# A change to a kernel

A Trainium2 kernel in Tile for eight cores. Each change is traced through the code before it is run; then its result is given, and at the end why.

## The inputs

From the reference program:

~~~python
kernel_name = 'mk_seq_preln_d1_jaxref_r4_55715e'
~~~

The reference program's inputs, by name, type and shape, before any split over the cores:

~~~text
L0_attn_x: bfloat16 [16, 512, 256]
L0_attn_ln0_w: bfloat16 [256]
L0_attn_ln0_b: bfloat16 [256]
L0_attn_ln1_w: bfloat16 [4, 256]
L0_attn_ln1_b: bfloat16 [4, 256]
L0_attn_ln2_w: bfloat16 [4, 256]
L0_attn_ln2_b: bfloat16 [4, 256]
L0_attn_time_decay: bfloat16 [4, 256]
L0_attn_time_first: bfloat16 [4, 256]
L0_attn_tmk: bfloat16 [4, 256]
L0_attn_tmv: bfloat16 [4, 256]
L0_attn_tmr: bfloat16 [4, 256]
L0_attn_Wk: bfloat16 [4, 256, 256]
L0_attn_Wv: bfloat16 [4, 256, 256]
L0_attn_Wr: bfloat16 [4, 256, 256]
L0_attn_Wo: bfloat16 [4, 256, 256]
L0_attn_cmk: bfloat16 [4, 256]
L0_attn_cmr: bfloat16 [4, 256]
L0_attn_Wck: bfloat16 [4, 1024, 256]
L0_attn_Wcv: bfloat16 [4, 256, 1024]
L0_attn_Wcr: bfloat16 [4, 256, 256]
L0_ffn_Wc: bfloat16 [256, 32, 4]
L0_ffn_bc: bfloat16 [32, 4]
L0_ffn_W1: bfloat16 [32, 4, 256, 32]
L0_ffn_b1: bfloat16 [32, 4, 32]
L0_ffn_W2: bfloat16 [32, 4, 256, 32]
L0_ffn_b2: bfloat16 [32, 4, 256]
~~~

## The kernel

This version passes the check below.

~~~python
from concourse import mybir
import concourse.bass as bass
F32 = mybir.dt.float32
BF = mybir.dt.bfloat16
F16 = mybir.dt.float16
A = mybir.AluOpType
AF = mybir.ActivationFunctionType
L, T, C, FF, NB = 4, 512, 256, 1024, 2
EPS = 1e-5
P0 = -12000.0
BIG = 1e30
LN16 = 2.772588722239781
RMIN = -36.0
def input_shard_spec():
    return {"L0_attn_x": (("core_a", "core_b", "hbm"), None, None)}
def kernel(tc, ins, outs):
    from contextlib import ExitStack
    with ExitStack() as st:
        _build(tc, ins, outs, st)
def _build(tc, ins, outs, st):
    nc = tc.nc
    v, g, s, pe = nc.vector, nc.gpsimd, nc.scalar, nc.tensor
    out = outs[0]
    ins = {k: a[tuple(slice(None) for _ in a.shape)] for k, a in ins.items()}
    out = out[:, :, :]
    X = {k[len("L0_attn_"):]: a for k, a in ins.items() if k.startswith("L0_attn_")}
    M = {k[len("L0_ffn_"):]: a for k, a in ins.items() if k.startswith("L0_ffn_")}
    cst = st.enter_context(tc.sbuf_pool(name="cst", bufs=1))
    wk = st.enter_context(tc.sbuf_pool(name="wk", bufs=2))
    psA = st.enter_context(tc.psum_pool(name="psA", bufs=4))
    psF = st.enter_context(tc.psum_pool(name="psF", bufs=4))
    def pa(dt=F32, name="pa"):
        return psA.tile([128, 512 if dt is F32 else 1024], dt, name=name, tag="pa")
    def pf(dt=F32, name="pf"):
        return psF.tile([128, 512 if dt is F32 else 1024], dt, name=name, tag="pf")
    s.preload_act_table_set("natural_log_exp_and_others")
    x0 = [cst.tile([128, 4, C], BF, name=f"x0_{b}") for b in range(NB)]
    lnw0 = cst.tile([128, C], BF, name="lnw0")
    lnb0 = cst.tile([128, C], BF, name="lnb0")
    PN = ["ln1_w", "ln1_b", "ln2_w", "ln2_b", "time_decay", "time_first", "tmk", "tmv", "tmr", "cmk", "cmr"]
    prow = cst.tile([44, C], BF, name="prow")
    WS = {"Wk": (256, 256), "Wv": (256, 256), "Wr": (256, 256), "Wo": (256, 256), "Wck": (1024, 256),
          "Wcr": (256, 256), "Wcv": (256, 1024)}
    MIXN = {"Wk": "tmk", "Wv": "tmv", "Wr": "tmr", "Wcr": "cmr"}
    W, FT = {}, {}
    def load_w(n, l):
        rows, cols = WS[n]
        t = wk.tile([128, cols // 128, rows], BF, name="w" + n, tag="raw" if n in MIXN else "w" + n,
                    bufs=4 if n in MIXN else 2)
        W[n, l] = t
        nc.sync.dma_start_transpose(out=t[:], in_=X[n][l])
    for b in range(NB):
        nc.sync.dma_start(out=x0[b][:], in_=X["x"][b].rearrange("(i p) c -> p i c", p=128))
        if b == 0:
            for i, n in enumerate(PN):
                nc.scalar.dma_start(out=prow[4 * i:4 * i + 4, :], in_=X[n])
            nc.scalar.dma_start(out=lnw0[:], in_=X["ln0_w"].partition_broadcast(128))
            nc.scalar.dma_start(out=lnb0[:], in_=X["ln0_b"].partition_broadcast(128))
            for n in ("Wk", "Wv", "Wr"):
                load_w(n, 0)
    for n in ("Wo", "Wcr", "Wck", "Wcv"):
        load_w(n, 0)
    def w_(n, l, kt, lo, hi):
        return W[n, l][:, kt, lo:hi]
    def fold(n, l, engs):
        ft_ = "fA" if n in ("Wk", "Wv") else "fB"
        if n in ("Wk", "Wr"):
            FT[ft_] = wk.tile([128, 2, 2, 2, 256], F16, name=ft_, tag=ft_, bufs=2)
        t = FT[ft_][:, 0 if n in ("Wk", "Wr") else 1]
        raw = W[n, l]
        k = 0
        for ab, pr_ in ((0, par), (1, par1m)):
            for ct in range(2):
                e = engs[k % len(engs)]
                k += 1
                sc = pr_(MIXN[n], l, ct)
                if e is s:
                    s.activation(t[:, ab, ct, :], raw[:, ct, :], AF.Copy, scale=sc)
                else:
                    e.tensor_scalar(t[:, ab, ct, :], raw[:, ct, :], sc, 0.0, A.mult, A.add)
        W[n, l] = t
    w1 = cst.tile([128, 2, 128, 32], BF, name="w1")
    w2t = cst.tile([128, 32, 256], BF, name="w2t")
    wc = cst.tile([128, 2, 128], BF, name="wc")
    b2n = cst.tile([128, 256], BF, name="b2n")
    b2p = cst.tile([128, 8, 32], BF, name="b2p")
    LB = cst.tile([3, 128], BF, name="LB")
    RT = cst.tile([3, 512], BF, name="RT")
    b1n = cst.tile([32, 128], BF, name="b1n")
    b1T = cst.tile([128, 32], F32, name="b1T")
    B1X = cst.tile([128, 32, 4, 16], BF, name="B1X")
    def moe_loads():
        for dh in range(2):
            nc.sync.dma_start(out=w1[:, dh], in_=M["W1"].rearrange("e s (p h) f -> h p (e s) f", h=2)[dh])
        nc.sync.dma_start(out=wc[:], in_=M["Wc"].rearrange("(h p) e s -> p h (e s)", p=128))
        nc.sync.dma_start(out=b2n[:], in_=M["b2"].rearrange("e s d -> (e s) d"))
        nc.sync.dma_start(out=b1n[:], in_=M["b1"].rearrange("e s f -> (e s f)").rearrange("(j q) -> j q", q=128))
        g.tensor_copy(b2p[:], b2n[:].rearrange("p (q k) -> p k q", k=8))
    def moe_w2(q):
        w2 = wk.tile([128, 8, 8, 32], BF, name="w2", tag="yi", bufs=1)
        for e4 in range(4):
            nc.sync.dma_start(out=w2[32 * e4:32 * e4 + 32],
                              in_=M["W2"][8 * q:8 * q + 8].rearrange("e s (p h) f -> s p e h f", h=8)[e4])
        v.transpose(w2t[:, q * 8:q * 8 + 8, :].rearrange("p a b -> p (a b)"), w2[:].rearrange("p a b c -> p (a b c)"))
    def moe_consts():
        tief = wk.tile([1, 512], F32, name="tief", tag="yi", bufs=1)
        tieh = wk.tile([1, 512], BF, name="tieh", tag="ga", bufs=2)
        tiel = wk.tile([1, 512], BF, name="tiel", tag="gb", bufs=2)
        g.memset(LB[:], 1.0)
        nc.sync.dma_start(out=LB[0:1], in_=M["bc"].rearrange("e s -> (e s)").unsqueeze(0))
        g.iota(tief[:].rearrange("p (a b) -> p a b", b=32), pattern=[[0, 16], [1, 32]], base=0, channel_multiplier=0,
               allow_small_or_imprecise_dtypes=True)
        g.tensor_scalar(tief[:], tief[:], 1e-6 / 31.0, 0.0, A.mult, A.add)
        g.tensor_copy(tieh[:], tief[:])
        g.tensor_tensor(tiel[:], tief[:], tieh[:], A.subtract)
        g.memset(RT[:], 1.0)
        nc.sync.dma_start(out=RT[1:2], in_=tieh[:])
        nc.sync.dma_start(out=RT[2:3], in_=tiel[:])
        b1p = pf(BF)
        pe.transpose(b1p[:, 0:32], b1n[:], idb[0:32, 0:32])
        v.tensor_copy(b1T[:], b1p[:, 0:32])
        gneg = cst.tile([128, 4], F32, name="gneg")
        g.tensor_scalar(gneg[:], gm[:], BIG, -BIG, A.mult, A.add)
        for e in range(4):
            bq = cst.tile([128, 32], F32, name="bq", tag=f"bq{e}")
            g.tensor_scalar(bq[:], b1T[:], gm[:, e:e + 1], gneg[:, e:e + 1], A.mult, A.add)
            g.tensor_copy(B1X[:, :, e, :], bq[:].unsqueeze(2).to_broadcast([128, 32, 16]))
    def ident(dt, val, name):
        t = cst.tile([128, 128], dt, name=name)
        g.memset(t[:], 0.0)
        g.affine_select(out=t[:], in_=t[:], compare_op=A.not_equal, fill=val, base=0, pattern=[[-1, 128]],
                        channel_multiplier=1)
        return t
    idb = ident(BF, 1.0, "idb")
    idp = ident(F16, 1.0, "idp")
    idn = ident(F16, -1.0, "idn")
    gm = cst.tile([128, 4], F32, name="gm")
    g.memset(gm[:], 1.0)
    g.affine_select(out=gm[:], in_=gm[:], compare_op=A.is_ge, fill=0.0, base=0, pattern=[[-32, 4]], channel_multiplier=1)
    g.affine_select(out=gm[:], in_=gm[:], compare_op=A.is_ge, fill=0.0, base=31, pattern=[[32, 4]], channel_multiplier=-1)
    ln16 = cst.tile([128, 1], F32, name="ln16")
    g.memset(ln16[:], LN16)
    one = cst.tile([128, 1], F32, name="one")
    g.memset(one[:], 1.0)
    epsc = cst.tile([128, 1], F32, name="epsc")
    g.memset(epsc[:], EPS)
    rmn = cst.tile([128, 1], F32, name="rmn")
    g.memset(rmn[:], -RMIN)
    pps = pf(BF)
    for ct in range(2):
        pe.transpose(pps[:, ct * 64:ct * 64 + 44], prow[:, ct * 128:ct * 128 + 128], idb[0:44, 0:44])
    prm = cst.tile([128, 2, 44], F32, name="prm")
    v.tensor_copy(prm[:], pps[:, 0:128].rearrange("p (a b) -> p a b", b=64)[:, :, 0:44])
    def par(n, l, ct):
        i = PN.index(n) * 4 + l
        return prm[:, ct, i:i + 1]
    prm2 = cst.tile([128, 2, 20], F32, name="prm2")
    v.tensor_scalar(prm2[:], prm[:, :, 24:44], -1.0, 1.0, A.mult, A.add)
    wdec = cst.tile([128, 2, 4], F32, name="wdec")
    s.activation(wdec[:], prm[:, :, 16:20], AF.Exp)
    v.tensor_scalar(wdec[:], wdec[:], -1.0, None, A.mult)
    def par1m(n, l, ct):
        i = (PN.index(n) - 6) * 4 + l
        return prm2[:, ct, i:i + 1]
    xr = [cst.tile([128, 4, C], F32, name=f"xr{b}") for b in range(NB)]
    hA = [cst.tile([128, 2, 513], F16, name=f"hA{b}") for b in range(NB)]
    hF = [cst.tile([128, 2, 513], F16, name=f"hF{b}") for b in range(NB)]
    ppT = [[cst.tile([128, 513], F16, name=f"pp{b}{o}") for o in range(2)] for b in range(NB)]
    aaT = [[cst.tile([128, 513], F16, name=f"aa{b}{o}") for o in range(2)] for b in range(NB)]
    bbT = [[cst.tile([128, 513], F16, name=f"bb{b}{o}") for o in range(2)] for b in range(NB)]
    for b in range(NB):
        g.memset(hA[b][:, :, 0:1], 0.0)
        g.memset(hF[b][:, :, 0:1], 0.0)
        for o in range(2):
            g.memset(ppT[b][o][:, 0:1], P0)
            g.memset(aaT[b][o][:, 0:1], 0.0)
            g.memset(bbT[b][o][:, 0:1], 0.0)
    def stats(src, b):
        st6 = wk.tile([128, 4, 6], F32, name="st6", tag=f"st6{b}")
        mv = wk.tile([128, 4, 2], F32, name="mv", tag=f"mv{b}")
        for i in range(4):
            v.bn_stats(st6[:, i, :], src[:, i, :])
            v.bn_aggr(mv[:, i, :], st6[:, i, :])
        rs = wk.tile([128, 4], F32, name="rs", tag=f"rs{b}")
        s.activation(rs[:], mv[:, :, 1], AF.Ln, bias=epsc[:])
        s.activation(rs[:], rs[:], AF.Exp, scale=-0.5)
        return mv, rs
    def norm16(src, b):
        mv, rs = stats(src, b)
        z = wk.tile([128, 4, C], F16, name="z", tag=f"z{b}", bufs=1)
        for i in range(4):
            v.tensor_scalar(z[:, i, :], src[:, i, :], mv[:, i, 0:1], rs[:, i:i + 1], A.subtract, A.mult)
        return z
    def to_cm(z, pool):
        pz = pool(F16)
        pzv = pz[:].rearrange("p (c t) -> p c t", c=2)
        for ct in range(2):
            for i in range(4):
                pe.transpose(pzv[:, ct, i * 128:(i + 1) * 128], z[:, i, ct * 128:(ct + 1) * 128], idp[:])
        return pzv
    def ln_cm(src, b, h, wn, bn, l, pool):
        z = norm16(src, b)
        pz = to_cm(z, pool)
        for ct in range(2):
            s.activation(h[:, ct, 1:513], pz[:, ct, :], AF.Identity, scale=par(wn, l, ct), bias=par(bn, l, ct))
    def mix(h, b, n, l, tag):
        xk = wk.tile([128, 2, T], F16, name="xk", tag=f"xk{tag}{b}", bufs=1)
        for ct in range(2):
            ga = wk.tile([128, T], F16, name="ga", tag="ga")
            gb = wk.tile([128, T], F16, name="gb", tag="gb")
            g.tensor_scalar(ga[:], h[:, ct, 0:512], par1m(n, l, ct), 0.0, A.mult, A.add)
            v.tensor_scalar(gb[:], h[:, ct, 1:513], par(n, l, ct), None, A.mult)
            v.tensor_tensor(xk[:, ct, :], ga[:], gb[:], A.add)
        return xk
    def init(b):
        mv, rs = stats(x0[b], b)
        t1 = wk.tile([128, 4], F32, name="t1i", tag=f"t1i{b}")
        t2 = wk.tile([128, 4], F32, name="t2i", tag=f"t2i{b}")
        cb = wk.tile([128, 4], F32, name="cbi", tag=f"cbi{b}")
        g.tensor_tensor(t1[:], rs[:], rs[:], A.mult)
        g.tensor_tensor(t1[:], t1[:], mv[:, :, 1], A.mult)
        s.activation(t1[:], t1[:], AF.Ln, bias=epsc[:])
        s.activation(t2[:], t1[:], AF.Exp, scale=-0.5)
        g.tensor_tensor(cb[:], t2[:], rs[:], A.mult)
        y = wk.tile([128, 4, C], F32, name="yi", tag="yi", bufs=1)
        for i in range(4):
            v.tensor_scalar(y[:, i, :], x0[b][:, i, :], mv[:, i, 0:1], cb[:, i:i + 1], A.subtract, A.mult)
        v.tensor_tensor(y[:], y[:], lnw0[:].unsqueeze(1).to_broadcast([128, 4, C]), A.mult)
        v.tensor_tensor(xr[b][:], y[:], lnb0[:].unsqueeze(1).to_broadcast([128, 4, C]), A.add)
    def attn(b, l):
        h = hA[b]
        ln_cm(xr[b], b, h, "ln1_w", "ln1_b", l, pa)
        yield
        rw = wk.tile([128, 2, T], F16, name="rw", tag=f"rw{b}", bufs=1)
        yield
        def proj(n, ot):
            p = pa()
            f = W[n, l]
            for ab in range(2):
                for ct in range(2):
                    pe.matmul(p[:], f[:, ab, ct, ot * 128:ot * 128 + 128], h[:, ct, 1 - ab:513 - ab],
                              start=(ab + ct == 0), stop=(ab + ct == 2))
            return p
        for ot in range(2):
            pp, aa, bb = ppT[b][ot], aaT[b][ot], bbT[b][ot]
            wd = wdec[:, ot, l:l + 1]
            kp = proj("Wk", ot)
            v.tensor_tensor_scan(pp[:, 1:513], wd.to_broadcast([128, 512]), kp[:], P0, A.add, A.max)
            yield
            pe.matmul(kp[:], idn[:], pp[:, 1:513], start=False, stop=True, skip_group_check=True)
            e2b = wk.tile([128, T], F16, name="e2b", tag=f"e2b{b}", bufs=2)
            s.activation(e2b[:], kp[:], AF.Exp)
            r1 = pa()
            pe.matmul(r1[:], idp[:], pp[:, 0:512], start=True, stop=False)
            pe.matmul(r1[:], idn[:], pp[:, 1:513], start=False, stop=True)
            e1b = wk.tile([128, T], F32, name="e1b", tag=f"e1b{b}", bufs=2)
            s.activation(e1b[:], r1[:], AF.Exp, bias=wd)
            vp = proj("Wv", ot)
            v16 = wk.tile([128, T], F16, name="v16", tag=f"v16{b}", bufs=2)
            s.activation(v16[:], vp[:], AF.Copy)
            yield
            v.tensor_tensor_scan(bb[:, 1:512], e1b[:, 0:511], e2b[:, 0:511], 0.0, A.mult, A.add)
            e2v = wk.tile([128, T], F16, name="e2v", tag=f"e2v{b}", bufs=2)
            v.tensor_tensor(e2v[:], e2b[:], v16[:], A.mult)
            pe.matmul(kp[:], idp[:], pp[:, 1:513], start=False, stop=False, skip_group_check=True)
            pe.matmul(kp[:], idn[:], pp[:, 0:512], start=False, stop=True, skip_group_check=True)
            y16 = wk.tile([128, T], F16, name="y16", tag=f"t1{b}", bufs=2)
            s.activation(y16[:], kp[:], AF.Relu, bias=par("time_first", l, ot))
            pe.matmul(kp[:], idn[:], y16[:], start=False, stop=True, skip_group_check=True)
            E1 = wk.tile([128, T], F16, name="E1", tag=f"E1{b}", bufs=2)
            E2 = wk.tile([128, T], F16, name="E2", tag=f"E2{b}", bufs=2)
            s.activation(E1[:], y16[:], AF.Exp, scale=-1.0)
            s.activation(E2[:], kp[:], AF.Exp, bias=par("time_first", l, ot))
            yield
            v.tensor_tensor_scan(aa[:, 1:512], e1b[:, 0:511], e2v[:, 0:511], 0.0, A.mult, A.add)
            rp = proj("Wr", ot)
            er = wk.tile([128, T], F32, name="er", tag=f"er{b}", bufs=2)
            s.activation(er[:], rp[:], AF.Relu, bias=rmn[:])
            s.activation(er[:], er[:], AF.Exp, scale=-1.0, bias=rmn[:])
            yield
            t3 = wk.tile([128, T], F16, name="t3", tag=f"e2b{b}", bufs=2)
            v.tensor_tensor(t3[:], E1[:], bb[:, 0:512], A.mult)
            dn = pa()
            pe.matmul(dn[:], idp[:], t3[:], start=True, stop=False)
            pe.matmul(dn[:], idp[:], E2[:], start=False, stop=True)
            zz = er
            v.scalar_tensor_tensor(zz[:], er[:], 1.0, dn[:], A.add, A.mult)
            s.activation(zz[:], zz[:], AF.Ln)
            gg = wk.tile([128, T], F16, name="gg", tag=f"t1{b}", bufs=2)
            s.activation(gg[:], zz[:], AF.Exp, scale=-1.0)
            yield
            t1 = E1
            t2 = wk.tile([128, T], F16, name="t2", tag=f"t2{b}", bufs=2)
            g.tensor_tensor(t2[:], E2[:], v16[:], A.mult)
            v.tensor_tensor(t1[:], E1[:], aa[:, 0:512], A.mult)
            v.tensor_tensor(t1[:], t1[:], t2[:], A.add)
            v.tensor_tensor(rw[:, ot, :], t1[:], gg[:], A.mult)
            yield
        for hh in range(2):
            po = pa()
            for ii in range(2):
                i = hh * 2 + ii
                for ot in range(2):
                    pe.matmul(po[:, ii * 256:ii * 256 + 256], rw[:, ot, i * 128:i * 128 + 128], w_("Wo", l, ot, 0, 256),
                              start=(ot == 0), stop=(ot == 1))
            xs = xr[b][:, 2 * hh:2 * hh + 2, :]
            v.tensor_tensor(xs, xs, po[:].rearrange("p (a c) -> p a c", a=2), A.add)
        yield
    def ffn(b, l, folds):
        h = hF[b]
        ln_cm(xr[b], b, h, "ln2_w", "ln2_b", l, pf)
        yield
        xk = mix(h, b, "cmk", l, "k")
        yield
        kf = wk.tile([128, 8, T], F16, name="kf", tag=f"kf{b}", bufs=1)
        for ft in range(8):
            p = pf()
            for ct in range(2):
                pe.matmul(p[:], w_("Wck", l, ct, ft * 128, ft * 128 + 128), xk[:, ct, :], start=(ct == 0), stop=(ct == 1))
            rl = wk.tile([128, T], F16, name="rl", tag="rl")
            s.activation(rl[:], p[:], AF.Relu, scale=0.25)
            (v if ft in (0, 3, 6) else g).tensor_tensor(kf[:, ft, :], rl[:], rl[:], A.mult)
            if ft % 2:
                if folds:
                    fold(("Wk", "Wv", "Wr", "Wcr")[ft // 2], l + 1, (g,))
                yield
        sg = wk.tile([128, 4, C], F16, name="sg", tag=f"rw{b}", bufs=1)
        for hh in range(2):
            p = pf()
            for ii in range(2):
                i = hh * 2 + ii
                f = W["Wcr", l]
                for ab in range(2):
                    for ct in range(2):
                        pe.matmul(p[:, ii * 256:ii * 256 + 256], h[:, ct, i * 128 + 1 - ab:i * 128 + 129 - ab],
                                  f[:, ab, ct, :], start=(ab + ct == 0), stop=(ab + ct == 2))
            er = wk.tile([128, T], F32, name="erf", tag=f"er{b}", bufs=2)
            s.activation(er[:], p[:], AF.Relu, bias=rmn[:])
            s.activation(er[:], er[:], AF.Exp, scale=-1.0, bias=rmn[:])
            s.activation(er[:], er[:], AF.Ln, bias=one[:])
            s.activation(sg[:, 2 * hh:2 * hh + 2, :].rearrange("p a c -> p (a c)"), er[:], AF.Exp, scale=-1.0, bias=ln16[:])
            yield
        for hh in range(2):
            p = pf()
            for ii in range(2):
                i = hh * 2 + ii
                for ft in range(8):
                    pe.matmul(p[:, ii * 256:ii * 256 + 256], kf[:, ft, i * 128:i * 128 + 128], w_("Wcv", l, ft, 0, 256),
                              start=(ft == 0), stop=(ft == 7))
            gt = wk.tile([128, 2, C], F32, name="gt", tag=f"e1b{b}", bufs=2)
            v.tensor_tensor(gt[:], sg[:, 2 * hh:2 * hh + 2, :], p[:].rearrange("p (a c) -> p a c", a=2), A.mult)
            xs = xr[b][:, 2 * hh:2 * hh + 2, :]
            g.tensor_tensor(xs, xs, gt[:], A.add)
            yield
    def moe(b):
        x1 = xr[b]
        v.tensor_tensor(x1[:], x1[:], x0[b][:], A.add)
        n16 = norm16(x1, b)
        pz = to_cm(n16, pa)
        nT = wk.tile([128, 2, T], F16, name="nT", tag=f"xkk{b}", bufs=1)
        s.activation(nT[:], pz, AF.Copy)
        yield
        lg = pa()
        for ct in range(2):
            pe.matmul(lg[:], wc[:, ct, :], nT[:, ct, :], start=(ct == 0), stop=False)
        pe.matmul(lg[:], LB[:], RT[:], start=False, stop=True)
        mx = wk.tile([128, 16], F32, name="mx", tag="mx")
        lgv = lg[:].rearrange("p (n t) -> p n t", t=32)
        v.tensor_reduce(mx[:], lgv, mybir.AxisListType.X, A.max)
        pT = wk.tile([128, 16, 32], F16, name="pT", tag=f"pT{b}", bufs=1)
        v.tensor_tensor(pT[:], lgv, mx[:].unsqueeze(2).to_broadcast([128, 16, 32]), A.is_equal)
        yield
        pq = pa(F16)
        for i in range(4):
            pe.transpose(pq[:, i * 128:i * 128 + 128], pT[:, 4 * i:4 * i + 4, :].rearrange("p a b -> p (a b)"), idp[:])
        bd = wk.tile([128, 4, 4, 128], F16, name="bd", tag="yi", bufs=1)
        for k in range(4):
            v.tensor_scalar(bd[:, :, k, :], pq[:, 0:512].rearrange("p (i e) -> p i e", i=4), gm[:, k:k + 1], None, A.mult)
        yield
        P16 = wk.tile([128, 2, 128, 16], F16, name="P16", tag=f"kf{b}", bufs=1)
        for i in range(4):
            for dh in range(2):
                p = pa()
                pe.matmul(p[:], n16[:, i, :].rearrange("p (m h) -> p h m", h=2)[:, dh, :],
                          bd[:, i].rearrange("p k e -> p (k e)"), start=True, stop=True)
                o = P16[:, dh, :, 4 * i:4 * i + 4].rearrange("p e k -> p k e")
                src = p[:].rearrange("p (k e) -> p k e", k=4)
                if dh:
                    s.activation(o, src, AF.Copy)
                else:
                    v.tensor_copy(o, src)
            yield
        inr = wk.tile([128, 32, 64], F16, name="inr", tag="yi", bufs=1)
        for jb in range(4):
            p = pa()
            pe.matmul(p[:], idb[:], B1X[:, jb * 8:jb * 8 + 8].rearrange("p j e n -> p (j e n)"), start=True, stop=False,
                      skip_group_check=True)
            for jj in range(8):
                j = jb * 8 + jj
                o = p[:, jj * 64:jj * 64 + 64]
                for dh in range(2):
                    pe.matmul(o, w1[:, dh, 4 * j:4 * j + 4, :].rearrange("p e f -> p (e f)"), P16[:, dh, 4 * j:4 * j + 4, :].rearrange("p e n -> p (e n)"),
                              start=False, stop=(dh == 1), skip_group_check=True)
            s.activation(inr[:, jb * 8:jb * 8 + 8, :].rearrange("p a b -> p (a b)"), p[:], AF.Relu)
            yield
        RT16 = [wk.tile([128, 128, 16], F16, name=f"RT16{dh}", tag=("fA", "fB")[dh], bufs=2) for dh in range(2)]
        for jb in range(4):
            for dh in range(2):
                p = pa()
                for jj in range(8):
                    j = jb * 8 + jj
                    pe.matmul(p[:, jj * 64:jj * 64 + 64], w2t[:, j, dh * 128:dh * 128 + 128], inr[:, j, :],
                              start=True, stop=True)
                o = RT16[dh][:, jb * 32:jb * 32 + 32, :].rearrange("p a b -> p (a b)")
                if dh:
                    s.activation(o, p[:], AF.Copy)
                else:
                    v.tensor_copy(o, p[:])
            yield
        R16 = wk.tile([128, 16, 256], F16, name="R16", tag=f"kf{b}", bufs=1)
        for q in range(4):
            p = pa(F16)
            for n in range(4):
                for dh in range(2):
                    pe.transpose(p[:, n * 256 + dh * 128:n * 256 + dh * 128 + 128], RT16[dh][:, :, q * 4 + n], idp[:])
            o = R16[:, q * 4:q * 4 + 4, :].rearrange("p a b -> p (a b)")
            if q % 2:
                s.activation(o, p[:], AF.Copy)
            else:
                v.tensor_copy(o, p[:])
            yield
        mine = wk.tile([128, 4, C], BF, name="mine", tag=f"xkk{b}", bufs=1)
        every = [wk.tile([128, 8, C], BF, name="every", tag="wWck" if i % 2 else "wWcv", bufs=2) for i in range(4)]
        with tc.collective(replica_groups=[list(range(8))], shared_outs=[e_[:] for e_ in every], sems=4) as cc:
            for i in range(4):
                p = pa()
                po = p[:, 0:256]
                pe.matmul(po, pT[:, 4 * i:4 * i + 4, :].rearrange("p a b -> p (a b)"),
                          b2p[:].rearrange("p a b -> p (a b)"), start=True, stop=True, skip_group_check=True)
                for n in range(4):
                    pe.matmul(p[32 * n:32 * n + 32, 0:256], pT[:, 4 * i + n, :], R16[:, 4 * i + n, :],
                              start=False, stop=True, skip_group_check=True, tile_position=(0, 32 * n))
                v.tensor_tensor(mine[:, i, :].rearrange("p (q k) -> p q k", k=8),
                                x1[:, i, :].rearrange("p (q k) -> p q k", k=8),
                                po.rearrange("p (k q) -> p q k", k=8), A.add)
                cc.remote_dma_broadcast_einops(every[i][:], mine[:, i, :], remote_sem=cc.sems[i],
                                               repeat="R p f -> S p R f")
            for i in range(4):
                cc.wait_inc(cc.sems[i], 16, acquire=[every[i][:]])
        for i in range(4):
            nc.sync.dma_start(out=out.rearrange("(r b) (i p) c -> b i p r c", b=2, p=128)[b, i], in_=every[i][:])
        yield
    def prog(b):
        init(b)
        yield
        for l in range(L):
            yield from attn(b, l)
            if b == 0 and l + 1 < L:
                for n in ("Wk", "Wv", "Wr", "Wcr"):
                    load_w(n, l + 1)
                for n in ("Wo", "Wck", "Wcv"):
                    load_w(n, l + 1)
            yield
            if b == 0 and l == 0:
                moe_loads()
            if b == 1 and l < 2:
                moe_w2(2 * l)
            yield from ffn(b, l, b == 0 and l + 1 < L)
            if b == 1 and l < 2:
                moe_w2(2 * l + 1)
            if b == 1 and l == 2:
                moe_consts()
        yield from moe(b)
    fold("Wk", 0, (v, g, s))
    fold("Wv", 0, (g, v, s))
    fold("Wr", 0, (g,))
    fold("Wcr", 0, (g,))
    pr = [prog(0), prog(1)]
    LAG = 12
    done = [False, False]
    step = 0
    while not all(done):
        for b in range(NB):
            if b == 1 and step < LAG:
                continue
            if not done[b]:
                try:
                    next(pr[b])
                except StopIteration:
                    done[b] = True
        step += 1
~~~

## The check

Each version is built for the chip and then run in the instruction-level simulator with its race detector on. The run must end, and the outputs must be finite and agree with the reference within bounds. A version can fail by a data race, a semaphore race, a deadlock, NaN or inf, wrong values, a read of memory that it has not written, or a refusal by the build. The simulator fills memory that was never written with NaN and refuses most reads of bytes that still belong to an earlier tile. Tile gives a tile its slot at its first write; tiles of one tag take their slots in the order in which the code first writes them, while other ready work may be reordered; a deadlock over slots is found when the kernel is built. The race detector takes semaphore waits and drains, with what follows from them, as order. Queue order serves between TensorE's matmuls and transposes, except in the row-tile case below; on another engine it does not order a compute instruction's write after an earlier compute instruction's read, whatever the distance. It also counts as data races, when nothing orders them, two engines on one PSUM bank and 32-partition quadrant, reads included; two matmuls from different row tiles of one tiling mode into one bank and quadrant; and two Pool instructions in which different Q7 cores both read or both write the same 16 partitions, the cores being counted from each operand's start partition. A wait on an engine's compute instruction covers its earlier compute instructions. Most reads of SBUF or PSUM bytes last written under another tensor's name are refused, padding included.

## Change 1, to the kernel above

~~~diff
--- before.py
+++ after.py
@@ -49,16 +49,15 @@
                     bufs=4 if n in MIXN else 2)
         W[n, l] = t
         nc.sync.dma_start_transpose(out=t[:], in_=X[n][l])
-    for b in range(NB):
-        nc.sync.dma_start(out=x0[b][:], in_=X["x"][b].rearrange("(i p) c -> p i c", p=128))
-        if b == 0:
-            for i, n in enumerate(PN):
-                nc.scalar.dma_start(out=prow[4 * i:4 * i + 4, :], in_=X[n])
-            nc.scalar.dma_start(out=lnw0[:], in_=X["ln0_w"].partition_broadcast(128))
-            nc.scalar.dma_start(out=lnb0[:], in_=X["ln0_b"].partition_broadcast(128))
-            for n in ("Wk", "Wv", "Wr"):
-                load_w(n, 0)
-    for n in ("Wo", "Wcr", "Wck", "Wcv"):
+    nc.sync.dma_start(out=x0[0][:], in_=X["x"][0].rearrange("(i p) c -> p i c", p=128))
+    nc.gpsimd.dma_start(out=lnw0[:], in_=X["ln0_w"].partition_broadcast(128))
+    nc.gpsimd.dma_start(out=lnb0[:], in_=X["ln0_b"].partition_broadcast(128))
+    for i, n in enumerate(PN):
+        (nc.scalar if i < 7 else nc.gpsimd).dma_start(out=prow[4 * i:4 * i + 4, :], in_=X[n])
+    for n in ("Wk", "Wv"):
+        load_w(n, 0)
+    nc.sync.dma_start(out=x0[1][:], in_=X["x"][1].rearrange("(i p) c -> p i c", p=128))
+    for n in ("Wr", "Wo", "Wcr", "Wck", "Wcv"):
         load_w(n, 0)
     def w_(n, l, kt, lo, hi):
         return W[n, l][:, kt, lo:hi]
@@ -175,27 +174,31 @@
             g.memset(ppT[b][o][:, 0:1], P0)
             g.memset(aaT[b][o][:, 0:1], 0.0)
             g.memset(bbT[b][o][:, 0:1], 0.0)
-    def stats(src, b):
-        st6 = wk.tile([128, 4, 6], F32, name="st6", tag=f"st6{b}")
-        mv = wk.tile([128, 4, 2], F32, name="mv", tag=f"mv{b}")
-        for i in range(4):
-            v.bn_stats(st6[:, i, :], src[:, i, :])
+    def rsqrt(o, var):
+        s.activation(o, var, AF.Ln, bias=epsc[:])
+        s.activation(o, o, AF.Exp, scale=-0.5)
+    def stats(src, b, hh):
+        st6 = wk.tile([128, 2, 6], F32, name="st6", tag=f"st6{b}{hh}")
+        mv = wk.tile([128, 2, 2], F32, name="mv", tag=f"mv{b}{hh}")
+        for i in range(2):
+            v.bn_stats(st6[:, i, :], src[:, 2 * hh + i, :])
             v.bn_aggr(mv[:, i, :], st6[:, i, :])
-        rs = wk.tile([128, 4], F32, name="rs", tag=f"rs{b}")
-        s.activation(rs[:], mv[:, :, 1], AF.Ln, bias=epsc[:])
-        s.activation(rs[:], rs[:], AF.Exp, scale=-0.5)
+        rs = wk.tile([128, 2], F32, name="rs", tag=f"rs{b}{hh}")
+        rsqrt(rs[:], mv[:, :, 1])
         return mv, rs
     def norm16(src, b):
-        mv, rs = stats(src, b)
         z = wk.tile([128, 4, C], F16, name="z", tag=f"z{b}", bufs=1)
-        for i in range(4):
-            v.tensor_scalar(z[:, i, :], src[:, i, :], mv[:, i, 0:1], rs[:, i:i + 1], A.subtract, A.mult)
+        for hh in range(2):
+            mv, rs = stats(src, b, hh)
+            for i in range(2):
+                v.tensor_scalar(z[:, 2 * hh + i, :], src[:, 2 * hh + i, :], mv[:, i, 0:1], rs[:, i:i + 1],
+                                A.subtract, A.mult)
         return z
     def to_cm(z, pool):
         pz = pool(F16)
         pzv = pz[:].rearrange("p (c t) -> p c t", c=2)
-        for ct in range(2):
-            for i in range(4):
+        for i in range(4):
+            for ct in range(2):
                 pe.transpose(pzv[:, ct, i * 128:(i + 1) * 128], z[:, i, ct * 128:(ct + 1) * 128], idp[:])
         return pzv
     def ln_cm(src, b, h, wn, bn, l, pool):
@@ -213,26 +216,26 @@
             v.tensor_tensor(xk[:, ct, :], ga[:], gb[:], A.add)
         return xk
     def init(b):
-        mv, rs = stats(x0[b], b)
-        t1 = wk.tile([128, 4], F32, name="t1i", tag=f"t1i{b}")
-        t2 = wk.tile([128, 4], F32, name="t2i", tag=f"t2i{b}")
-        cb = wk.tile([128, 4], F32, name="cbi", tag=f"cbi{b}")
-        g.tensor_tensor(t1[:], rs[:], rs[:], A.mult)
-        g.tensor_tensor(t1[:], t1[:], mv[:, :, 1], A.mult)
-        s.activation(t1[:], t1[:], AF.Ln, bias=epsc[:])
-        s.activation(t2[:], t1[:], AF.Exp, scale=-0.5)
-        g.tensor_tensor(cb[:], t2[:], rs[:], A.mult)
         y = wk.tile([128, 4, C], F32, name="yi", tag="yi", bufs=1)
-        for i in range(4):
-            v.tensor_scalar(y[:, i, :], x0[b][:, i, :], mv[:, i, 0:1], cb[:, i:i + 1], A.subtract, A.mult)
-        v.tensor_tensor(y[:], y[:], lnw0[:].unsqueeze(1).to_broadcast([128, 4, C]), A.mult)
-        v.tensor_tensor(xr[b][:], y[:], lnb0[:].unsqueeze(1).to_broadcast([128, 4, C]), A.add)
+        for hh in range(2):
+            mv, rs = stats(x0[b], b, hh)
+            t1 = wk.tile([128, 2], F32, name="t1i", tag=f"t1i{b}{hh}")
+            cb = wk.tile([128, 2], F32, name="cbi", tag=f"cbi{b}{hh}")
+            v.tensor_tensor(t1[:], rs[:], rs[:], A.mult)
+            v.tensor_tensor(t1[:], t1[:], mv[:, :, 1], A.mult)
+            rsqrt(t1[:], t1[:])
+            v.tensor_tensor(cb[:], t1[:], rs[:], A.mult)
+            for i in range(2 * hh, 2 * hh + 2):
+                v.tensor_scalar(y[:, i, :], x0[b][:, i, :], mv[:, i - 2 * hh, 0:1], cb[:, i - 2 * hh:i - 2 * hh + 1],
+                                A.subtract, A.mult)
+            h2 = slice(2 * hh, 2 * hh + 2)
+            v.tensor_tensor(y[:, h2], y[:, h2], lnw0[:].unsqueeze(1).to_broadcast([128, 2, C]), A.mult)
+            v.tensor_tensor(xr[b][:, h2], y[:, h2], lnb0[:].unsqueeze(1).to_broadcast([128, 2, C]), A.add)
     def attn(b, l):
         h = hA[b]
         ln_cm(xr[b], b, h, "ln1_w", "ln1_b", l, pa)
         yield
         rw = wk.tile([128, 2, T], F16, name="rw", tag=f"rw{b}", bufs=1)
-        yield
         def proj(n, ot):
             p = pa()
             f = W[n, l]
@@ -241,61 +244,71 @@
                     pe.matmul(p[:], f[:, ab, ct, ot * 128:ot * 128 + 128], h[:, ct, 1 - ab:513 - ab],
                               start=(ab + ct == 0), stop=(ab + ct == 2))
             return p
-        for ot in range(2):
-            pp, aa, bb = ppT[b][ot], aaT[b][ot], bbT[b][ot]
-            wd = wdec[:, ot, l:l + 1]
-            kp = proj("Wk", ot)
-            v.tensor_tensor_scan(pp[:, 1:513], wd.to_broadcast([128, 512]), kp[:], P0, A.add, A.max)
-            yield
-            pe.matmul(kp[:], idn[:], pp[:, 1:513], start=False, stop=True, skip_group_check=True)
-            e2b = wk.tile([128, T], F16, name="e2b", tag=f"e2b{b}", bufs=2)
-            s.activation(e2b[:], kp[:], AF.Exp)
+        def tl(name, dt=F16, tag=None):
+            return wk.tile([128, T], dt, name=f"{name}{b}", tag=f"{tag or name}{b}", bufs=2)
+        R2 = range(2)
+        wd = [wdec[:, ot, l:l + 1] for ot in R2]
+        uu = [par("time_first", l, ot) for ot in R2]
+        pp, aa, bb = ppT[b], aaT[b], bbT[b]
+        kp, e2b, e1b, v16, e2v, y16, E1, E2, er = ([None, None] for _ in range(9))
+        for ot in R2:
+            kp[ot] = proj("Wk", ot)
+            v.tensor_tensor_scan(pp[ot][:, 1:513], wd[ot].to_broadcast([128, 512]), kp[ot][:], P0, A.add, A.max)
+        yield
+        for ot in R2:
+            pe.matmul(kp[ot][:], idn[:], pp[ot][:, 1:513], start=False, stop=True, skip_group_check=True)
+            e2b[ot] = tl("e2b")
+            s.activation(e2b[ot][:], kp[ot][:], AF.Exp)
             r1 = pa()
-            pe.matmul(r1[:], idp[:], pp[:, 0:512], start=True, stop=False)
-            pe.matmul(r1[:], idn[:], pp[:, 1:513], start=False, stop=True)
-            e1b = wk.tile([128, T], F32, name="e1b", tag=f"e1b{b}", bufs=2)
-            s.activation(e1b[:], r1[:], AF.Exp, bias=wd)
+            pe.matmul(r1[:], idp[:], pp[ot][:, 0:512], start=True, stop=False)
+            pe.matmul(r1[:], idn[:], pp[ot][:, 1:513], start=False, stop=True)
+            e1b[ot] = tl("e1b", F32)
+            s.activation(e1b[ot][:], r1[:], AF.Exp, bias=wd[ot])
+            v.tensor_tensor_scan(bb[ot][:, 1:512], e1b[ot][:, 0:511], e2b[ot][:, 0:511], 0.0, A.mult, A.add)
+        yield
+        for ot in R2:
             vp = proj("Wv", ot)
-            v16 = wk.tile([128, T], F16, name="v16", tag=f"v16{b}", bufs=2)
-            s.activation(v16[:], vp[:], AF.Copy)
-            yield
-            v.tensor_tensor_scan(bb[:, 1:512], e1b[:, 0:511], e2b[:, 0:511], 0.0, A.mult, A.add)
-            e2v = wk.tile([128, T], F16, name="e2v", tag=f"e2v{b}", bufs=2)
-            v.tensor_tensor(e2v[:], e2b[:], v16[:], A.mult)
-            pe.matmul(kp[:], idp[:], pp[:, 1:513], start=False, stop=False, skip_group_check=True)
-            pe.matmul(kp[:], idn[:], pp[:, 0:512], start=False, stop=True, skip_group_check=True)
-            y16 = wk.tile([128, T], F16, name="y16", tag=f"t1{b}", bufs=2)
-            s.activation(y16[:], kp[:], AF.Relu, bias=par("time_first", l, ot))
-            pe.matmul(kp[:], idn[:], y16[:], start=False, stop=True, skip_group_check=True)
-            E1 = wk.tile([128, T], F16, name="E1", tag=f"E1{b}", bufs=2)
-            E2 = wk.tile([128, T], F16, name="E2", tag=f"E2{b}", bufs=2)
-            s.activation(E1[:], y16[:], AF.Exp, scale=-1.0)
-            s.activation(E2[:], kp[:], AF.Exp, bias=par("time_first", l, ot))
-            yield
-            v.tensor_tensor_scan(aa[:, 1:512], e1b[:, 0:511], e2v[:, 0:511], 0.0, A.mult, A.add)
+            v16[ot] = tl("v16")
+            s.activation(v16[ot][:], vp[:], AF.Copy)
+            e2v[ot] = tl("e2v")
+            v.tensor_tensor(e2v[ot][:], e2b[ot][:], v16[ot][:], A.mult)
+            v.tensor_tensor_scan(aa[ot][:, 1:512], e1b[ot][:, 0:511], e2v[ot][:, 0:511], 0.0, A.mult, A.add)
+        yield
+        for ot in R2:
+            pe.matmul(kp[ot][:], idp[:], pp[ot][:, 1:513], start=False, stop=False, skip_group_check=True)
+            pe.matmul(kp[ot][:], idn[:], pp[ot][:, 0:512], start=False, stop=True, skip_group_check=True)
+            y16[ot] = tl("y16", tag="t1")
+            s.activation(y16[ot][:], kp[ot][:], AF.Relu, bias=uu[ot])
+            pe.matmul(kp[ot][:], idn[:], y16[ot][:], start=False, stop=True, skip_group_check=True)
+            E1[ot] = tl("E1")
+            E2[ot] = tl("E2")
+            s.activation(E1[ot][:], y16[ot][:], AF.Exp, scale=-1.0)
+            s.activation(E2[ot][:], kp[ot][:], AF.Exp, bias=uu[ot])
+        yield
+        for ot in R2:
             rp = proj("Wr", ot)
-            er = wk.tile([128, T], F32, name="er", tag=f"er{b}", bufs=2)
-            s.activation(er[:], rp[:], AF.Relu, bias=rmn[:])
-            s.activation(er[:], er[:], AF.Exp, scale=-1.0, bias=rmn[:])
-            yield
-            t3 = wk.tile([128, T], F16, name="t3", tag=f"e2b{b}", bufs=2)
-            v.tensor_tensor(t3[:], E1[:], bb[:, 0:512], A.mult)
+            er[ot] = tl("er", F32)
+            s.activation(er[ot][:], rp[:], AF.Relu, bias=rmn[:])
+            s.activation(er[ot][:], er[ot][:], AF.Exp, scale=-1.0, bias=rmn[:])
+        yield
+        for ot in R2:
+            t3 = tl("t3", tag="e2b")
+            v.tensor_tensor(t3[:], E1[ot][:], bb[ot][:, 0:512], A.mult)
             dn = pa()
             pe.matmul(dn[:], idp[:], t3[:], start=True, stop=False)
-            pe.matmul(dn[:], idp[:], E2[:], start=False, stop=True)
-            zz = er
-            v.scalar_tensor_tensor(zz[:], er[:], 1.0, dn[:], A.add, A.mult)
+            pe.matmul(dn[:], idp[:], E2[ot][:], start=False, stop=True)
+            zz = er[ot]
+            v.scalar_tensor_tensor(zz[:], er[ot][:], 1.0, dn[:], A.add, A.mult)
             s.activation(zz[:], zz[:], AF.Ln)
-            gg = wk.tile([128, T], F16, name="gg", tag=f"t1{b}", bufs=2)
+            t2 = tl("t2")
+            g.tensor_tensor(t2[:], E2[ot][:], v16[ot][:], A.mult)
+            t1 = E1[ot]
+            v.tensor_tensor(t1[:], E1[ot][:], aa[ot][:, 0:512], A.mult)
+            v.tensor_tensor(t1[:], t1[:], t2[:], A.add)
+            gg = tl("gg", tag="t1")
             s.activation(gg[:], zz[:], AF.Exp, scale=-1.0)
-            yield
-            t1 = E1
-            t2 = wk.tile([128, T], F16, name="t2", tag=f"t2{b}", bufs=2)
-            g.tensor_tensor(t2[:], E2[:], v16[:], A.mult)
-            v.tensor_tensor(t1[:], E1[:], aa[:, 0:512], A.mult)
-            v.tensor_tensor(t1[:], t1[:], t2[:], A.add)
             v.tensor_tensor(rw[:, ot, :], t1[:], gg[:], A.mult)
-            yield
+        yield
         for hh in range(2):
             po = pa()
             for ii in range(2):
@@ -309,6 +322,10 @@
     def ffn(b, l, folds):
         h = hF[b]
         ln_cm(xr[b], b, h, "ln2_w", "ln2_b", l, pf)
+        if l == L - 1:
+            for hh in range(2):
+                h2 = slice(2 * hh, 2 * hh + 2)
+                g.tensor_tensor(xr[b][:, h2], xr[b][:, h2], x0[b][:, h2], A.add)
         yield
         xk = mix(h, b, "cmk", l, "k")
         yield
@@ -354,7 +371,6 @@
             yield
     def moe(b):
         x1 = xr[b]
-        v.tensor_tensor(x1[:], x1[:], x0[b][:], A.add)
         n16 = norm16(x1, b)
         pz = to_cm(n16, pa)
         nT = wk.tile([128, 2, T], F16, name="nT", tag=f"xkk{b}", bufs=1)
@@ -373,16 +389,21 @@
         pq = pa(F16)
         for i in range(4):
             pe.transpose(pq[:, i * 128:i * 128 + 128], pT[:, 4 * i:4 * i + 4, :].rearrange("p a b -> p (a b)"), idp[:])
-        bd = wk.tile([128, 4, 4, 128], F16, name="bd", tag="yi", bufs=1)
-        for k in range(4):
-            v.tensor_scalar(bd[:, :, k, :], pq[:, 0:512].rearrange("p (i e) -> p i e", i=4), gm[:, k:k + 1], None, A.mult)
+        bd = [wk.tile([128, 2, 4, 128], F16, name="bd", tag=f"er{b}", bufs=2) for _ in range(2)]
+        for q in range(2):
+            src = pq[:, 256 * q:256 * q + 256].rearrange("p (i e) -> p i e", i=2)
+            for k in range(4):
+                if k % 2:
+                    s.activation(bd[q][:, :, k, :], src, AF.Copy, scale=gm[:, k:k + 1])
+                else:
+                    v.tensor_scalar(bd[q][:, :, k, :], src, gm[:, k:k + 1], None, A.mult)
         yield
         P16 = wk.tile([128, 2, 128, 16], F16, name="P16", tag=f"kf{b}", bufs=1)
         for i in range(4):
             for dh in range(2):
                 p = pa()
                 pe.matmul(p[:], n16[:, i, :].rearrange("p (m h) -> p h m", h=2)[:, dh, :],
-                          bd[:, i].rearrange("p k e -> p (k e)"), start=True, stop=True)
+                          bd[i // 2][:, i % 2].rearrange("p k e -> p (k e)"), start=True, stop=True)
                 o = P16[:, dh, :, 4 * i:4 * i + 4].rearrange("p e k -> p k e")
                 src = p[:].rearrange("p (k e) -> p k e", k=4)
                 if dh:
@@ -390,7 +411,7 @@
                 else:
                     v.tensor_copy(o, src)
             yield
-        inr = wk.tile([128, 32, 64], F16, name="inr", tag="yi", bufs=1)
+        inr = [wk.tile([128, 16, 64], F16, name="inr", tag=f"e1b{b}", bufs=2) for _ in range(2)]
         for jb in range(4):
             p = pa()
             pe.matmul(p[:], idb[:], B1X[:, jb * 8:jb * 8 + 8].rearrange("p j e n -> p (j e n)"), start=True, stop=False,
@@ -401,7 +422,7 @@
                 for dh in range(2):
                     pe.matmul(o, w1[:, dh, 4 * j:4 * j + 4, :].rearrange("p e f -> p (e f)"), P16[:, dh, 4 * j:4 * j + 4, :].rearrange("p e n -> p (e n)"),
                               start=False, stop=(dh == 1), skip_group_check=True)
-            s.activation(inr[:, jb * 8:jb * 8 + 8, :].rearrange("p a b -> p (a b)"), p[:], AF.Relu)
+            s.activation(inr[jb // 2][:, jb % 2 * 8:jb % 2 * 8 + 8, :].rearrange("p a b -> p (a b)"), p[:], AF.Relu)
             yield
         RT16 = [wk.tile([128, 128, 16], F16, name=f"RT16{dh}", tag=("fA", "fB")[dh], bufs=2) for dh in range(2)]
         for jb in range(4):
@@ -409,7 +430,7 @@
                 p = pa()
                 for jj in range(8):
                     j = jb * 8 + jj
-                    pe.matmul(p[:, jj * 64:jj * 64 + 64], w2t[:, j, dh * 128:dh * 128 + 128], inr[:, j, :],
+                    pe.matmul(p[:, jj * 64:jj * 64 + 64], w2t[:, j, dh * 128:dh * 128 + 128], inr[j // 16][:, j % 16, :],
                               start=True, stop=True)
                 o = RT16[dh][:, jb * 32:jb * 32 + 32, :].rearrange("p a b -> p (a b)")
                 if dh:
@@ -471,12 +492,8 @@
             if b == 1 and l == 2:
                 moe_consts()
         yield from moe(b)
-    fold("Wk", 0, (v, g, s))
-    fold("Wv", 0, (g, v, s))
-    fold("Wr", 0, (g,))
-    fold("Wcr", 0, (g,))
     pr = [prog(0), prog(1)]
-    LAG = 12
+    LAG = 8
     done = [False, False]
     step = 0
     while not all(done):
@@ -489,3 +506,8 @@
                 except StopIteration:
                     done[b] = True
         step += 1
+        if step == 1:
+            fold("Wk", 0, (v, g))
+            fold("Wv", 0, (g, v))
+            fold("Wr", 0, (g, v))
+            fold("Wcr", 0, (g,))
~~~

### Trace

1. Hunks, in order.
 - Loads: `x0`, `lnw0`, `lnb0`, `prow` and the `raw` weights are reordered; some copies move to the gpsimd queue.
 - `stats`, `norm16`, `to_cm`: split into halves, tags `st6{b}{hh}`, `mv{b}{hh}`, `rs{b}{hh}`; transpose loop swapped.
 - `init`: halves, with `t1i`/`cbi` on Vector and `t2i` gone.
 - `attn`: one loop over `ot` becomes several, both `kp` banks held at once; tags `e2b`, `e1b`, `t1`, `er` and others, two slots each.
 - `ffn`: at `l == L - 1`, Pool adds `x0` into `xr`; `moe` drops that add.
 - `moe`: `bd` becomes two tiles on `er{b}`, `inr` two on `e1b{b}`; half of the `bd` writes go to ScalarE.
 - End: folds move to `if step == 1`; `LAG` goes from 12 to 8.

2. Loads. Does a queue lack the needed DMA kind? The transposes stay in `load_w` on `nc.sync`. The moved copies are plain or broadcast-source copies, legal from gpsimd. `prow` rows 0 to 27 come from scalar and 28 to 43 from gpsimd: disjoint, 44 in all. `pe.transpose(pps...)` reads them under the same tile, so Tile waits on both queues. `x0[1]` is first read by `init(1)`, much later. Closed.

3. Fold time. Is a raw weight multiplied before folding? The first `next(pr[0])` ends at the yield after `init(0)`; `step` becomes 1 and the four folds are issued. `attn(0, 0)` begins at the second `next`, and `proj` reads `W[n, l]` then, so it gets the folded tile. Four raw tiles fit `bufs=4`. `load_w(n, 1)` comes at the tenth call, after the folds have read the old raw tiles. The `(v, g)` branch uses `tensor_scalar` with a `[128,1]` pointer and 0.0, legal on both. Closed.

4. Statistics. `mv[:, i, 0:1]` pairs with `src[:, 2 * hh + i, :]`; `rs` is `[128, 2]` against `mv[:, :, 1]` of `[128, 2]`. In `init`, i runs 0,1 then 2,3 and `i - 2 * hh` runs 0,1 both times. `rsqrt(t1[:], t1[:])` runs Ln and then Exp in place; `cb = t1 * rs` equals the former `t2 * rs`. All of `z`, `y` and `xr` is written over the two halves. In `to_cm` each transpose writes its own 128 columns and nothing accumulates, so the swap changes no value.

5. Calls by hand. `attn` now yields 8 times (ln, kp, r1, vp, y16, rp, t3, po), `prog` once, `ffn` 10 times: a period of 19. Batch 0 has `init` at call 1 and attention at 2–9, 21–28, 40–47, 59–66. Batch 1 starts 8 later: attention at 10–17, 29–36, 48–55, 67–74. Batch 0's `moe` is at 78–97, batch 1's at 86–105.

6. PSUM slots: can both batches hold `kp[0]` and `kp[1]`, filling all four `pa` slots, so that `r1` has none? `kp` is live from the second yield segment to the fifth: batch 0 at 3–6, batch 1 at 11–14, and 22–25 against 30–33. They never overlap in code order, and first writes of tag `pa` follow code order. Within one batch: kp0, kp1, r1(0), r1(1), then vp(0) takes r1(0)'s slot after the `e1b` activation has read it, and vp(1) takes r1(1)'s. rp comes after the last read of `kp`. No later allocation is needed to free an earlier one. `ffn` uses `pf`. In `moe` each `pa` tile is written and consumed inside one segment, so the overlap 86–97 also runs through. Closed.

7. SBUF tag slots in `attn`. `e2b`: e2b[0], e2b[1], then t3(0) over e2b[0], whose readers (the bb scan and the `e2v` product) come earlier in the code; t3(1) likewise. `t1`: y16[0], y16[1], gg(0), gg(1); y16 is last read by the matmul and by E1's activation. `er`, `E1`, `E2`, `v16` and `e1b` hold exactly two live tiles. No third first write occurs while two are still needed.

8. Accumulation on `kp`. Proj starts with start=True and sets the bits in its own bank; the later `start=False` matmuls give k-pp, then k-pp+pp-pp_prev, then minus y16, in the old order. `kp[1]` is another bank, so its `first_mm` does not touch `kp[0]`: the Trainium skill's PSUM page gives the zero region as one bank times the quadrants written.

9. Write after read on Vector: `t1 = E1[ot]` is overwritten after `t3` read E1. Tile tracks both accesses to the tile E1 and orders the write after `t3`'s read. For `aa` in the next layer, the `xs` add waits on `po`, which waits on `rw`, written after t1. Closed.

10. The moved add. Does anything read `xr` between the Pool add and `moe` expecting the value without `x0`? `ln_cm` reads `xr` before it in code, and Tile orders the Pool write after those reads. Then only `xs + gt` touches `xr`. The sum is xr + x0 + gt in fp32, a changed rounding order only. F32 with BF inputs on Pool already has the form of `tief - tieh`. All Pool operands start at partition 0, so each core keeps its own partitions.

11. `bd`. `src` is `pq[:, 256q:256q+256]`, i of 2, e of 128; q=1 covers columns 256–511, all transposed. `bd[i // 2][:, i % 2]` gives `[128, 512]`, as before. Size: 2*4*128*2 = 2048 bytes, the same as `er`. ScalarE and Vector now both read one PSUM bank: is that a collision? The Trainium skill's PSUM page counts reads against reads. But both access the one tile `pq`, and Tile serializes any same-bank pair from two engines within a tensor. The `Copy` with pointer scale is the form already present in `fold`, and zero times a finite value is finite. Closed.

12. `inr`. jb = 0: `inr[0][:, 0:8]`; jb = 1: `[0][:, 8:16]`; jb = 3: `[1][:, 8:16]`. Readers: j = 0 → [0][0], j = 16 → [1][0], j = 31 → [1][15]. 16*64*2 = 2048 bytes fits `e1b`, whose `gt` tiles are done. `yi` now serves only y, `w2` and `tief`, in code order.

13. Weight reuse under `LAG` 8. Layer 2's `load_w` is at call 29; batch 1's ffn of layer 0 ends at 28. Layer 2's folds are at 32–35, after the last use of layer 0's `fB` at 26. `moe_consts` is at 67, before `LB` at 79 and `B1X` at 85. `moe_w2` is at 19, 29, 38, 48, before `w2t` at 89. `every` at 97 reuses slots last read at 85.

14. Space. cst is about 76,400 bytes; wk without statistics about 125,200. Statistics slots grow from 24 to 40, at most 5,120 bytes even at 128 each. About 206,700 against about 212,800: it fits.

15. Weighing. No fault followed to a failure. The riskiest new access is the read of `pq` by two engines, closed by Tile's same-bank serialization; next is holding both `kp` banks, closed by disjoint call windows (3–6 against 11–14). The forecast is a pass.

Verdict before the run: it passes the check (chance of passing: 83 in 100).

### Result

The version passed the check.

## Why change 1 passed

A near version deadlocked:

~~~text
concourse.bass_interp.DeadlockException: Deadlock detected!
Tile bd_3258 (needed by I-3259, InstTensorScalarPtr from kernel.py::394) is waiting for a slot of tag 'yi' of pool 'wk' (bufs=1); all of that tag's slots are held by inr_3114.
If the tiles on a line above must be live at the same time, raise bufs= for their tag or give some of them another tag.
Core 0, ins I-3260, InstTensorScalarPtr from kernel.py::394 deadlocked waiting for instruction I-3259, InstTensorScalarPtr from kernel.py::394 to start in instruction I-3260
[cut]
~~~

From that version to this one (the hunks that bear on the fault; one other is left out):

~~~diff
--- before.py
+++ after.py
@@ -390,7 +390,12 @@
         for i in range(4):
             pe.transpose(pq[:, i * 128:i * 128 + 128], pT[:, 4 * i:4 * i + 4, :].rearrange("p a b -> p (a b)"), idp[:])
-        bd = wk.tile([128, 4, 4, 128], F16, name="bd", tag="yi", bufs=1)
-        for k in range(4):
-            v.tensor_scalar(bd[:, :, k, :], pq[:, 0:512].rearrange("p (i e) -> p i e", i=4), gm[:, k:k + 1], None, A.mult)
+        bd = [wk.tile([128, 2, 4, 128], F16, name="bd", tag=f"er{b}", bufs=2) for _ in range(2)]
+        for q in range(2):
+            src = pq[:, 256 * q:256 * q + 256].rearrange("p (i e) -> p i e", i=2)
+            for k in range(4):
+                if k % 2:
+                    s.activation(bd[q][:, :, k, :], src, AF.Copy, scale=gm[:, k:k + 1])
+                else:
+                    v.tensor_scalar(bd[q][:, :, k, :], src, gm[:, k:k + 1], None, A.mult)
         yield
         P16 = wk.tile([128, 2, 128, 16], F16, name="P16", tag=f"kf{b}", bufs=1)
@@ -399,5 +404,5 @@
                 p = pa()
                 pe.matmul(p[:], n16[:, i, :].rearrange("p (m h) -> p h m", h=2)[:, dh, :],
-                          bd[:, i].rearrange("p k e -> p (k e)"), start=True, stop=True)
+                          bd[i // 2][:, i % 2].rearrange("p k e -> p (k e)"), start=True, stop=True)
                 o = P16[:, dh, :, 4 * i:4 * i + 4].rearrange("p e k -> p k e")
                 src = p[:].rearrange("p (k e) -> p k e", k=4)
@@ -407,5 +412,5 @@
                     v.tensor_copy(o, src)
             yield
-        inr = wk.tile([128, 32, 64], F16, name="inr", tag="yi", bufs=1)
+        inr = [wk.tile([128, 16, 64], F16, name="inr", tag=f"e1b{b}", bufs=2) for _ in range(2)]
         for jb in range(4):
             p = pa()
@@ -426,5 +431,5 @@
                 for jj in range(8):
                     j = jb * 8 + jj
-                    pe.matmul(p[:, jj * 64:jj * 64 + 64], w2t[:, j, dh * 128:dh * 128 + 128], inr[:, j, :],
+                    pe.matmul(p[:, jj * 64:jj * 64 + 64], w2t[:, j, dh * 128:dh * 128 + 128], inr[j // 16][:, j % 16, :],
                               start=True, stop=True)
                 o = RT16[dh][:, jb * 32:jb * 32 + 32, :].rearrange("p a b -> p (a b)")
~~~

The place most likely to break is the overlap of the two batches in `moe` under `LAG = 8`. Batch 0 writes `inr` at calls 85–88 and reads it in the `RT16` loop at 89–92. Batch 1 reaches `bd` at call 88.

In the near version both tiles used `tag="yi", bufs=1`. The message names this: `bd_3258`, needed by I-3259, waits for a `yi` slot held by `inr_3114`. The other half of the cycle is likely the order of first writes under tag `pa`. Batch 1's `P16` tiles at call 89 need `bd`, and they come before batch 0's `pa` tiles of the `RT16` loop for jb = 1 to 3, which must be written before `inr` is released.

The passing version uses `tag=f"er{b}"` for `bd` and `tag=f"e1b{b}"` for `inr`, two slots each per batch, so neither batch's `bd` or `inr` waits for a slot that the other batch holds.

In the kernel before the change, `LAG = 12` protected the shared slot. Batch 1's `bd` fell at call 120, just after batch 0's last `RT16` trip in that same step.

The deciding rule, that a tile takes a slot at its first write and first writes of a tag keep code order, is given with the check; the message agrees.

On a chip. No chip run of this version is shown, and a pass in the simulator leaves that open.

The trace in hindsight. Step 12 comes nearest to the deciding point: "`yi` now serves only y, `w2` and `tief`, in code order". Step 5's windows (78–97 and 86–105) recount correctly and hold the collision, but the trace never sets batch 1's `bd` at 88 against batch 0's `inr` readers at 89–92. Step 15 ranks the shared read of `pq` and the `kp` banks as riskiest instead. The pass settles for the checker the `pq` read, the four `pa` slots and the space total, which recounts to about the same sum.

To carry over. When the lag between two interleaved batches shrinks, place each single-slot tag shared by both on the call timeline, and check that one batch's first write comes after the other's last read in code order, or give each batch its own tag.
